# A change to a kernel

A Trainium2 kernel in raw Bass. Each change is traced through the code before it is run; then its result is given, and at the end why.

## The kernel

This version passes the check below. Parts that the changes do not touch are left out, as marked.

~~~python
from contextlib import ExitStack
import concourse.bass as bass
from concourse import mybir
ALU = mybir.AluOpType
ACT = mybir.ActivationFunctionType
AX = mybir.AxisListType
F32 = mybir.dt.float32
F32R = mybir.dt.float32r
F16 = mybir.dt.float16
BF16 = mybir.dt.bfloat16
P = 128
EPS = 1e-5
HEADS = 16
MAX_AHEAD = 4
LAG = 3
DMA = 16
def at_least(eng, sem, value):
    if isinstance(value, int) and value <= 0:
        return
    eng.wait_ge(sem, value)
def xattn_ffn(nc, x, ctx, norm_g, norm_b, tnorm_g, tnorm_b, Wq, bq, Wk, bk, Wv, bv,
              U1, V1, b1, U2, V2, b2, out):
    B, T, D = x.shape
    N, L = ctx.shape[1], ctx.shape[2]
    HD = D // HEADS
    RANK, F = V1.shape
    assert D == 512 and RANK == P and HD == 32
    DC, LC, FC = D // P, L // P, F // P
    TB = 512
    TT = TB // P
    BLOCKS = B * T // TB
    PER_B = T // TB
    G = HEADS // 4
    J = 4
    KS = 3 * HD + 2
    VW = HD + 1
    HALF = HEADS // 2
    SCALE = float(HD) ** -0.5
    xf = x.rearrange("b t d -> (b t) d")
    of = out.rearrange("b t d -> (b t) d")
    with ExitStack() as stack:
# ... lines 42 to 45 left out
        def sem(name):
            return stack.enter_context(nc.semaphore(name))
        wq = sb("wq", [P, 2, DC, D], F32R)
        u1 = sb("u1", [P, 2, DC, RANK], F32R)
        v1 = sb("v1", [P, 2, F], F32R)
        u2 = sb("u2", [P, 2, FC, RANK], F32R)
        v2 = sb("v2", [P, 2, D], F32R)
        bqs = sb("bqs", [P, DC])
        b1s = sb("b1s", [P, FC])
        q_bias = sb("q_bias", [P, DC])
        b2_all = sb("b2_all", [P, D])
# ... lines 57 to 60 left out
        xn = sb("xn", [P, TT, D])
        ytmp = sb("ytmp", [P, 2, D])
        y_half = [ytmp[:, tt // 2, D // 2 * (tt % 2):D // 2 * (tt % 2 + 1)] for tt in range(TT)]
        xt = sb("xt", [P, 2, DC, TB], F32R)
# ... lines 65 to 67 left out
        qs = sb("qs", [P, J, G, TB], F32R)
# ... lines 69 to 71 left out
        ks = sb("ks", [KS, J, G, N], F32R)
        kbd = sb("kbd", [P, G, J * N], F32R)
        vs = sb("vs", [N, HEADS, 3, VW], BF16)
        mv1 = sb("mv1", [P, TT, 2])
        ln1 = sb("ln1", [P, 6, TT])
        st2 = sb("st2", [P, TT, 2, 6])
        st1 = st2[:, :, 1, :]
# ... lines 79 to 84 left out
        pair = [psum(f"pair{i}") for i in range(2)]
        sc = [psum(f"sc{i}") for i in range(2)]
        dv = [psum(f"dv{i}") for i in range(4)]
        score_banks = [sc[0], pair[0], sc[1]]
        q_banks = [pair[1], pair[0], pair[1], dv[3]]
        hidden_banks = [sc[0], sc[1], pair[0]]
        t2_banks = [sc[0], sc[1], dv[0], dv[1]]
        t1_banks = [pair[0], sc[0], sc[1], pair[1]]
        k_dram = nc.dram_tensor("k_dram", (2, P, G, B, N), F32, kind="Internal").ap()
        v_dram = nc.dram_tensor("v_dram", (B, N, HEADS * 3 * VW), BF16, kind="Internal").ap()
        raw = pw[:, :, :].rearrange("p a f -> p (a f)").bitcast(F32)
        offset = [0]
        def stage(rows, cols, parts):
            a = raw[:, offset[0]:offset[0] + rows * cols].rearrange("p (c n) -> p c n", c=rows)
            offset[0] += rows * cols
            return a
        wq_raw = stage(DC, D, P)
        wk_raw = stage(LC, D, P)
        wv_raw = stage(LC, D, P)
        v2_raw = stage(1, D, P)
        u1_raw = stage(DC, RANK, P)
        u2_raw = stage(FC, RANK, P)
        v1_raw = x1[:, :, :].rearrange("p t d -> p (t d)")
        qflat = ql[:, :, :].rearrange("p g t -> p (g t)")
# ... lines 109 to 129 stand in the diff
        ph_done = sem("ph_done")
        pl_even = sem("pl_even"); pl_odd = sem("pl_odd")
        st1_part = sem("st1_part"); st1_done = sem("st1_done"); ln1_step = sem("ln1_step")
        norm1 = sem("norm1")
        rinv_done = sem("rinv_done"); x1_half = sem("x1_half"); x1_sum = sem("x1_sum"); tables_in = sem("tables_in")
        st2_part = sem("st2_part"); st2_done = sem("st2_done"); ln2_step = sem("ln2_step")
        norm2_act = sem("norm2_act"); norm2_dve = sem("norm2_dve"); x1_b2 = sem("x1_b2")
        h_hi = sem("h_hi"); h_even = sem("h_even"); h_odd = sem("h_odd")
        u2_done = sem("u2_done")
        m_red = sem("m_red"); m_hi = sem("m_hi"); m_lo = sem("m_lo")
        dve_waited = sem("dve_waited"); pool_waited = sem("pool_waited")
        LN1_STEPS, LN2_STEPS = 9, 6
# ... lines 142 to 147 stand in the diff
                if has_next:
                    p0 = PROLOGUE_PAIR + 14 * k
                    self.q = [p0, p0 + 1, p0 + 2, p0 + 7]
                    self.t2, self.pu1 = p0 + 3, p0 + 8
                    self.pu2 = p0 + 10 if has_x else p0 + 9
                    self.t1 = [p0 + 9, p0 + 11, p0 + 12, p0 + 13]
                    self.x_use = p0 - DC
# ... lines 155 to 159 left out
                self.v2 = d0 + 28 if has_next else d0 + 8
                self.sb, self.v1 = 32 * k, 32 * k + 16
# ... lines 162 to 171 left out
        T1_FIRST, Q_FIRST, T1_SECOND = 0, 4, 8
        block = stack.enter_context(nc.Block())
        @block.sync
        def _(sp):
            def tokens(ap, j):
                return ap[bass.ds(j * TB, TB), :].rearrange("(t p) d -> p t d", p=P)
            def load_keys(batch):
                for row, part in ((0, 0), (HD, 0), (2 * HD, 1)):
                    for j in range(J):
                        sp.dma_start(ks[row:row + HD, j].bitcast(F32),
                                     k_dram[part, HD * j:HD * (j + 1), :, bass.ds(batch, 1), :]
                                     .rearrange("d g b n -> d g (b n)")).then_inc(ks_in, DMA)
            def load_diagonal(batch):
                for j in range(J):
                    sp.dma_start(kbd[HD * j:HD * (j + 1), :, N * j:N * (j + 1)].bitcast(F32),
                                 k_dram[0, HD * j:HD * (j + 1), :, bass.ds(batch, 1), :]
                                 .rearrange("d g b n -> d g (b n)")).then_inc(kbd_in, DMA)
            def stack_q(a, b, low_in):
                for row, part, done in ((HD, ql, low_in), (0, qh, q_in), (2 * HD, qh, q_in)):
                    for j in range(J):
                        sp.dma_start(qs[row:row + HD, j, a:b].bitcast(F32),
                                     part[HD * j:HD * (j + 1), a:b].bitcast(F32)).then_inc(done, DMA)
            def stack_max():
                for part in range(2):
# ... lines 196 to 241 stand in the diff
                    load_diagonal((k + 1) // PER_B)
                    sp.wait_ge(sc_full, t.sb + HEADS)
                    load_keys((k + 1) // PER_B)
                    sp.wait_ge(dv_full, t.pv + 2 * TT)
                    sp.dma_start(vs[:].rearrange("n h i w -> n (h i w)"),
                                 v_dram[bass.ds((k + 1) // PER_B, 1)].rearrange("b n f -> (b n) f")
                                 ).then_inc(vs_in, DMA)
                    sp.wait_ge(pair_lo, t.q[1] + 1)
                    stack_q(0, G // 2, ql_in)
                if t.has_x:
                    sp.wait_ge(pair_full, t.t2 + DC)
                    sp.dma_start(xn[:], tokens(xf, k + 2)).then_inc(x_in, DMA)
                if t.has_next:
                    sp.wait_ge(pair_lo, t.q[G - 1] + 1)
                    stack_q(G // 2, G, ql_last_in)
                    sp.wait_ge(dv_free, t.mt + TT)
                    stack_max()
                sp.wait_ge(dv_free, t.v2 + TT)
# ... lines 260 to 263 left out
        def _(pe):
# ... lines 265 to 274 left out
            def turn_x(bank, c, tiles=range(TT)):
                for tt in tiles:
                    mm = pe.transpose(bank[:, P * tt:P * (tt + 1)], xn[:, tt, P * c:P * (c + 1)], ident[:])
                return mm
            def project_q(use, g, c, bank, x_use):
                if g == 0:
                    pe.wait_ge(pair_lo, x_use + c + 1)
                mm = three(bank[:], lambda i: wq[:, i, c, P * g:P * (g + 1)],
                           lambda i: xt[:, i, c, :], c == 0, c == DC - 1)
                if c == DC - 1:
                    mm.then_inc(pair_full, 1)
            def max_pass(use, s):
                g, tt = divmod(s, TT)
                bank = dv_bank(use + s, s)
                pe.matmul(bank[:, 0:J * N], qh[:, g, P * tt:P * (tt + 1)], kbd[:, g, :],
                          start=True, stop=True).then_inc(dv_full, 1)
            def turn_max(use, blk):
                pe.wait_ge(m_lo, blk + 1)
                at_least(pe, dv_free, use - 3)
                for tt in range(TT):
                    mm = pe.transpose(dv[0][0:2 * HEADS, P * tt:P * (tt + 1)], msp[:, tt, :], ident[:])
                mm.then_inc(dv_full, TT)
            def scores(t, h):
                g, j = divmod(h, J)
                if t.has_next and h < 3:
                    chunk = (None, 2, None)[h] if t is first else (1, 0, 2)[h]
                    if chunk is not None:
                        pe.wait_ge(pair_lo, t.x_use + chunk + 1)
# ... lines 303 to 311 stand in the diff
                          start=True, stop=True).then_inc(sc_full, 1)
            def weights_values(t, half, tt, h):
                o = dv[tt][:, VW * (h - HALF * half):VW * (h - HALF * half + 1)]
                w = [pw[0:N, i, TB * h + P * tt:TB * h + P * (tt + 1)] for i in range(2)]
                terms = [(0, 0), (0, 1), (0, 2), (1, 0), (1, 1)]
                for n, (i, v) in enumerate(terms):
                    mm = pe.matmul(o, w[i], vs[:, h, v, :], start=(n == 0), stop=(n == len(terms) - 1))
                return mm
            def weights_ready(t, h):
                pe.wait_ge(pl_odd if h % 2 else pl_even, HALF * t.k + h // 2 + 1)
            def output_rows(t, tt):
                if t.has_next and tt == TT - 1:
                    pe.wait_ge(dv_free, t.mt + TT)
                three(dv[(tt + 1) % TT][:], lambda i: mid[:, i, P * tt:P * (tt + 1)], lambda i: v2[:, i, :],
                      True, True).then_inc(dv_full, 1)
            pe.wait_ge(consts, 1)
            pe.wait_ge(setup_step, 1)
            for c in range(LC):
# ... lines 330 to 373 stand in the diff
                    scores(t, h)
                    if h < HALF:
                        if t.has_next and h % 2:
                            if h == 1:
                                pe.wait_ge(pair_lo, t.x_use + DC)
                            project_q(t.q[0], 0, h // 2, q_banks[0], t.x_use)
                    else:
# ... lines 381 to 385 left out
                        for tt in range(TT):
                            mm = weights_values(t, 0, tt, h - HALF)
                            if h == HEADS - 1:
                                mm.then_inc(dv_full, 1)
                if t.has_next:
                    pe.wait_ge(sc_done, t.sb + HEADS - 2)
                    for c in range(DC):
                        project_q(t.q[1], 1, c, q_banks[1], t.x_use)
                for tt in range(TT):
                    for h in range(HALF, HEADS):
# ... lines 396 to 399 left out
                        mm = weights_values(t, 1, tt, h)
                    mm.then_inc(dv_full, 1)
                if t.has_next:
                    pe.wait_ge(pair_lo, t.q[0] + 1)
                    for c in range(DC):
# ... lines 405 to 408 left out
                pe.wait_ge(sc_done, t.sb + HEADS)
                pe.wait_ge(dv_free, t.pv + TT + 2)
                pe.wait_ge(norm2_act, t.norm2)
                for c in range(DC):
                    turn_x(t2_banks[c], c, range(0, TT // 2))
                if t.has_next:
                    project_q(t.q[3], 3, 2, q_banks[3], t.x_use)
                pe.wait_ge(norm2_dve, t.norm2)
                for c in range(DC):
                    turn_x(t2_banks[c], c, range(TT // 2, TT)).then_inc(pair_full, 1)
# ... lines 419 to 425 stand in the diff
                mm.then_inc(pair_full, 1)
                if t.has_next:
                    pe.wait_ge(kbd_in, DMA * KBD_DMAS * (k + 2))
                    for s in range(MAX_AHEAD):
                        if s == 2:
                            pe.wait_ge(pair_lo, t.q[G - 1] + 1)
                        max_pass(t.sa, s)
                pe.wait_ge(pair_lo, t.pu1 + 1)
                for s in range(FC + LAG):
                    if s < FC:
                        if s >= 3:
                            pe.wait_ge(sc_done, t.v1 + s - 2)
                        three(hidden_banks[s % 3][:], lambda i: v1[:, i, P * s:P * (s + 1)], lambda i: mid[:, i, :],
                              True, True).then_inc(sc_full, 1)
                        if t.has_next and s + MAX_AHEAD < TT * G:
                            if s + MAX_AHEAD == (G - 1) * TT:
                                pe.wait_ge(pair_hi, t.q[G - 1] + 1)
                            max_pass(t.sa, s + MAX_AHEAD)
                    if s >= LAG:
# ... lines 445 to 448 left out
                        mm = three(acc[:], lambda i: u2[:, i, f, :], lambda i: x1t[:, i, f % 4, :],
                                   f == 0, f == FC - 1)
                        mm.then_inc(u2_done if f < FC - 1 else pair_full, 1)
                    if t.has_x and s == FC + LAG - 2:
                        pe.wait_ge(norm1, TT * (k + 3))
                        pe.wait_ge(sc_done, t.v1 + FC - 1)
                        turn_x(t1_banks[0], 0).then_inc(pair_full, 1)
                if t.has_next:
                    turn_max(t.mt, k + 1)
                if t.has_x:
                    for c in range(1, 3):
                        pe.wait_ge(sc_done, t.v1 + FC)
                        turn_x(t1_banks[c], c).then_inc(pair_full, 1)
                pe.wait_ge(pair_lo, t.pu2 + 1)
                for tt in range(TT):
                    output_rows(t, tt)
                    if t.has_x and tt == 0:
                        turn_x(t1_banks[DC - 1], DC - 1).then_inc(pair_full, 1)
            run(pe, body)
        @block.scalar
        def _(act):
            def high(use, bank, o, bias=None):
                act.wait_ge(pair_full, use + 1)
                if bias is None:
                    act.activation(o, bank[:], ACT.Copy).then_inc(pair_hi, 1)
                else:
                    act.activation(o, bank[:], ACT.Identity, bias=bias).then_inc(pair_hi, 1)
# ... lines 476 to 492 stand in the diff
            def body(t):
                k = t.k
                for h in range(HEADS):
                    act.wait_ge(sc_full, t.sb + h + 1)
                    at_least(act, pl_odd if h % 2 else pl_even, HALF * k + (h - 4) // 2 + 1)
                    ins = act.activation(pt[:, h % 4, :], score_banks[h % 3][0:N, :], ACT.Exp)
                    if h % 4 == 0:
# ... lines 500 to 506 stand in the diff
                    high(t.q[1], q_banks[1], qh[:, 1, :], q_bias[:, 1:2])
                act.wait_ge(ln2_step, LN2_STEPS * k + 4)
                for tt in range(2):
                    act.activation(xn[:, tt, :], x1[:, tt, :], ACT.Identity, bias=ln2[:, 3, tt:tt + 1],
                                   scale=ln2[:, 1, tt:tt + 1]).then_inc(norm2_act, 1)
                if t.has_next:
                    high(t.q[2], q_banks[2], qh[:, 2, :], q_bias[:, 2:3])
                for c in range(DC):
                    high(t.t2 + c, t2_banks[c], x1t[:, 0, c, :])
                if t.has_next:
                    high(t.q[3], q_banks[3], qh[:, 3, :], q_bias[:, 3:4])
                high(t.pu1, pair[0], mid[:, 0, :])
                if t.has_next:
                    act.wait_ge(ql_in, DMA * QL_DMAS * (k + 2))
# ... lines 521 to 527 stand in the diff
                                         bias=b1s[:, f:f + 1])
                    if f % 2 == 0:
                        ins = act.activation(x1t[:, 0, f % 4, :], hidden_banks[f % 3][:], ACT.Gelu_apprx_tanh,
                                             bias=b1s[:, f:f + 1])
                    ins.then_inc(sc_done, 1)
                    if t.has_x and f >= FC - TT:
# ... lines 534 to 541 stand in the diff
                if t.has_next:
                    load_table(ACT.Exp, 2 * k + 2)
                if t.has_x:
                    for c in range(1, DC):
                        high(t.t1[c], t1_banks[c], xt[:, 0, c, :])
            run(act, body)
        @block.vector
        def _(dve):
            def low(use, bank, o, hi, bias=None):
                dve.wait_ge(pair_hi, use + 1)
                if bias is None:
                    dve.tensor_tensor(o, bank[:], hi.bitcast(F32), ALU.subtract).then_inc(pair_lo, 1)
                else:
                    dve.scalar_tensor_tensor(out=o, in0=bank[:], scalar=bias, in1=hi.bitcast(F32),
                                             op0=ALU.add, op1=ALU.subtract).then_inc(pair_lo, 1)
            def stats(src, st, mv, part, done, n):
                for tt in range(TT):
                    ins = dve.bn_stats(st[:, tt, :], src[:, tt, :])
                ins.then_inc(part, 1)
                dve.wait_ge(part, n + 1)
                dve.nop().then_inc(dve_waited, 1)
                for tt in range(TT):
                    ins = dve.bn_aggr(mv[:, tt, :], st[:, tt, :])
                ins.then_inc(done, 1)
            def reduce_max(use, s):
                g, tt = divmod(s, TT)
                dve.wait_ge(dv_full, use + s + 1)
                o = mneg[:, tt, :].rearrange("p (j g) -> p j g", j=J)[:, :, g]
                dve.tensor_reduce(o, dv[s % 4][:, 0:J * N].rearrange("p (j n) -> p j n", j=J), AX.X, ALU.max,
                                  negate=True).then_inc(dv_free, 1)
            def split_max(blk, use):
                dve.wait_ge(dv_free, use)
                hi, lo = msp[:, :, 0:HEADS], msp[:, :, HEADS:2 * HEADS]
                dve.tensor_copy(hi.bitcast(F32R), mneg).then_inc(m_hi, 1)
                dve.wait_ge(m_hi, blk + 1)
                dve.tensor_tensor(lo.bitcast(F32R), mneg, hi, ALU.subtract).then_inc(m_lo, 1)
            def save_max(blk, use):
# ... lines 579 to 586 stand in the diff
            ins.then_inc(ctx_stats, 1)
            dve.wait_ge(ctx_stats, 1)
            for b in range(B):
                ins = dve.bn_aggr(mv2[0:N, b, :], st2[0:N, b, 0, :])
            ins.then_inc(ctx_stats, 1)
            dve.wait_ge(ctx_coef, 2)
            for b in range(B):
# ... lines 594 to 659 stand in the diff
                dve.wait_ge(dv_full, use + tt + 1)
                dve.tensor_tensor(x1[:, tt, :], dv[(tt + 1) % TT][:], x1[:, tt, :], ALU.add).then_inc(dv_free, 1)
            def divide(t, half, tt):
                bank = dv[tt][:, 0:HALF * VW].rearrange("p (h w) -> p h w", w=VW)
                u = TT * half + tt
                dve.wait_ge(dv_full, t.pv + u + 1)
                dve.reciprocal(rinv[:, tt % 2, :], bank[:, :, HD]).then_inc(rinv_done, 1)
                dve.wait_ge(rinv_done, 2 * TT * t.k + u + 1)
                dve.tensor_tensor(y_half[tt].rearrange("p (h d) -> p h d", d=HD), bank[:, :, 0:HD],
                                  rinv[:, tt % 2, :].unsqueeze(2).to_broadcast([P, HALF, HD]),
                                  ALU.mult).then_inc(dv_free, 1)
            def body(t):
                k = t.k
                for h in range(HEADS):
                    if h % 4:
                        dve.wait_ge(sc_done, t.sb + h + 1)
                        hi, lo = (pw[0:N, i, TB * h:TB * (h + 1)] for i in range(2))
                        dve.tensor_copy(hi, pt[:, h % 4, :]).then_inc(ph_done, 1)
                        if h % 2:
                            dve.wait_ge(ph_done, PH * k + 3 * (h // 4) + h % 4)
                            dve.tensor_tensor(lo, pt[:, h % 4, :], hi, ALU.subtract).then_inc(pl_odd, 1)
# ... lines 681 to 684 left out
                for tt in range(TT + 1):
# ... lines 686 to 691 left out
                    if tt:
                        done = tt - 1
                        dve.wait_ge(x1_sum, TT * k + done + 1)
                        ins = dve.bn_stats(st2[:, done, 1, :], x1[:, done, D // 2:D])
                        if done % 2:
# ... lines 697 to 699 left out
                            for i in (done - 1, done):
                                ins = dve.bn_aggr(mv2[:, i, :], st2[:, i, :, :])
# ... lines 702 to 716 left out
                for f in range(FC):
# ... lines 718 to 728 left out
                    if t.has_x:
                        if f == 1:
                            dve.wait_ge(x_in, DMA * (k + 3))
                        if 1 <= f < 1 + TT:
                            ins = dve.bn_stats(st1[:, f - 1, :], xn[:, f - 1, :])
                        if f == TT:
                            ins.then_inc(st1_part, 1)
                        if f == 1 + TT:
                            dve.wait_ge(st1_part, k + 3)
                            dve.nop().then_inc(dve_waited, 1)
                            for tt in range(TT):
                                ins = dve.bn_aggr(mv1[:, tt, :], st1[:, tt, :])
# ... lines 741 to 756 left out
        def _(pool):
            def coefficients1(n, part=None):
                mean, var = mv1[:, :, 0], mv1[:, :, 1]
                s = LN1_STEPS * n
                if part in (None, 0):
                    coefficients1_first(var, s)
                if part in (None, 1):
                    coefficients1_second(var, s)
                if part in (None, 2):
                    coefficients1_third(mean, s)
# ... lines 767 to 781 left out
            def coefficients1_third(mean, s):
# ... lines 783 to 789 left out
                pool.wait_ge(ln1_step, s + 9)
            def normalise(tt):
                pool.nop().then_inc(pool_waited, 1)
                pool.tensor_scalar(xn[:, tt, :], xn[:, tt, :], ln1[:, 4, tt:tt + 1], ln1[:, 5, tt:tt + 1],
                                   ALU.mult, ALU.add).then_inc(norm1, 1)
            def residual(t, half, tt):
                pool.wait_ge(dv_free, t.pv + TT * half + tt + 1)
                part = x1[:, tt, D // 2 * half:D // 2 * (half + 1)]
                pool.tensor_tensor(part, part, y_half[tt], ALU.add).then_inc(x1_sum if half else x1_half, 1)
            def coefficients2(t, half):
# ... lines 800 to 802 left out
                pool.nop().then_inc(pool_waited, 1)
                pool.tensor_scalar(ln2[:, 0, a:b], mv2[:, a:b, 1], EPS, 1.0, ALU.add, ALU.mult).then_inc(ln2_step, 1)
                pool.wait_ge(ln2_step, s + 1)
                pool.tensor_tensor(ln2[:, 1, a:b], ln2[:, 0, a:b], mhalf[:, a:b], ALU.pow).then_inc(ln2_step, 1)
                if half == 0:
                    pool.wait_ge(ln2_step, s + 2)
                    pool.tensor_tensor(ln2[:, 2, a:b], mv2[:, a:b, 0], ln2[:, 1, a:b], ALU.mult).then_inc(ln2_step, 1)
                    pool.wait_ge(ln2_step, s + 3)
                    pool.nop().then_inc(pool_waited, 1)
                    pool.tensor_scalar(ln2[:, 3, a:b], ln2[:, 2, a:b], -1.0, 0.0, ALU.mult,
                                       ALU.add).then_inc(ln2_step, 1)
            pool.memset(mhalf[:], -0.5)
            pool.memset(ident[:], 0.0).then_inc(const_step, 1)
# ... lines 816 to 844 stand in the diff
                    if h % 4:
                        pool.wait_ge(ph_done, PH * k + 3 * (h // 4) + h % 4)
                    else:
                        pool.wait_ge(sc_done, t.sb + h + 1)
                    hi, lo = (pw[0:N, i, TB * h:TB * (h + 1)] for i in range(2))
                    pool.tensor_tensor(lo, pt[:, h % 4, :], hi, ALU.subtract).then_inc(pl_even, 1)
# ... lines 851 to 858 left out
                for n in range(FC // 2):
                    f = 2 * n
                    pool.wait_ge(sc_done, t.v1 + f + 1)
                    pool.tensor_tensor(x1t[:, 1, f % 4, :], ql[:, f % 4, :], x1t[:, 0, f % 4, :].bitcast(F32),
                                       ALU.subtract).then_inc(h_even, 1)
                    if n in (0, 1, 2, 5):
                        tt = min(n, TT - 1)
                        if n == 0:
                            pool.wait_ge(norm2_act, t.norm2)
                            pool.wait_ge(norm2_dve, t.norm2)
                            if t is first:
                                pool.wait_ge(row_in, DMA * 2)
# ... lines 871 to 900 left out
~~~

## The check

Each version is built for the chip and then run in the instruction-level simulator with its race detector on. The run must end, and the outputs must be finite and agree with the reference within bounds. A version can fail by a data race, a semaphore race, a deadlock, NaN or inf, wrong values, a read of memory that it has not written, or a refusal by the build. The simulator fills memory that was never written with NaN and refuses most reads of bytes that still belong to an earlier tile.

## Change 1, to the kernel above

~~~diff
--- before.py
+++ after.py
@@ -109,21 +109,24 @@
         c_raw = qflat[0:N, 0:B * L].rearrange("p (b l) -> p b l", b=B)
         c_nrm = qflat[0:N, B * L:2 * B * L].rearrange("p (b l) -> p b l", b=B)
         c_t = ytmp[:, 1, 0:LC * B * N].rearrange("p (c n) -> p c n", c=LC)
+        other = raw[0:N, DC * D:DC * D + HEADS * 3 * VW // 2]
+        v_other = other.bitcast(BF16).rearrange("n (h i w) -> n h i w", h=HEADS, i=3)
+        vf = raw[0:N, DC * D + HEADS * 3 * VW // 2:DC * D + HEADS * 3 * VW // 2 + D]
         vecs = 2 * B * L
         ng, nb, tg, tb, bks = (qflat[:, vecs + 4 * i:vecs + 4 * i + n] for i, n in enumerate((DC, DC, LC, LC, DC)))
         kf = ytmp[:, 0, 0:B * N]
-        k_hl = [qs[:, g, 0:2, 0:B * N] for g in range(G)]
+        k_hl = qs[:, 0:G, 0:2, 0:B * N]
         bv_all = b2_all[0:N, :]
         x_in = sem("x_in"); x1_in = sem("x1_in"); out_done = sem("out_done")
-        ctx_in = sem("ctx_in"); vec_in = sem("vec_in"); row_in = sem("row_in")
-        wq_in = sem("wq_in"); wkv_in = sem("wkv_in"); v1_in = sem("v1_in"); ffn_in = sem("ffn_in")
+        ctx_in = sem("ctx_in"); kv_vec_in = sem("kv_vec_in"); vec_in = sem("vec_in"); row_in = sem("row_in")
+        wq_in = sem("wq_in"); wk_in = sem("wk_in"); wv_in = sem("wv_in"); v1_in = sem("v1_in"); ffn_in = sem("ffn_in")
         k_saved = sem("k_saved"); v_saved = sem("v_saved")
         ks_in = sem("ks_in"); kbd_in = sem("kbd_in"); vs_in = sem("vs_in")
         q_in = sem("q_in"); ql_in = sem("ql_in"); ql_last_in = sem("ql_last_in"); m_in = sem("m_in")
         consts = sem("consts"); cleared = sem("cleared"); const_step = sem("const_step")
         setup_pe = sem("setup_pe"); setup_dve = sem("setup_dve"); setup_step = sem("setup_step")
         ctx_stats = sem("ctx_stats"); ctx_coef = sem("ctx_coef")
-        w_hi = sem("w_hi"); w_lo = sem("w_lo"); wq_hi = sem("wq_hi"); wq_lo = sem("wq_lo")
+        w_hi = sem("w_hi"); w_lo = sem("w_lo"); u2_lo = sem("u2_lo"); wq_hi = sem("wq_hi"); wq_lo = sem("wq_lo")
         pair_full = sem("pair_full"); pair_hi = sem("pair_hi"); pair_lo = sem("pair_lo")
         sc_full = sem("sc_full"); sc_done = sem("sc_done")
         dv_full = sem("dv_full"); dv_free = sem("dv_free")
@@ -142,6 +145,7 @@
         PH = HEADS - HEADS // 4
         PROLOGUE_PAIR, PROLOGUE_DV = 3 * 4, TT * G + TT
         Q_DMAS, QL_DMAS, K_DMAS, KBD_DMAS = 4 * J, J, 3 * J, J
+        Q_FIRST_DMAS = 2 * J
         class Turn:
             def __init__(self, k, has_next=True, has_x=True):
                 self.k, self.has_next, self.has_x = k, has_next, has_x
@@ -196,46 +200,53 @@
                     sp.dma_start(qs[3 * HD + part:3 * HD + part + 1].bitcast(F32)
                                  .rearrange("p j g t -> p (j g) t"),
                                  mrow[HEADS * part:HEADS * (part + 1), :]).then_inc(m_in, DMA)
+            sp.dma_start(c_raw, ctx.rearrange("b n l -> n b l")).then_inc(ctx_in, DMA)
+            for dst, src in ((tg, tnorm_g), (tb, tnorm_b), (bks, bk)):
+                sp.dma_start(dst, src).then_inc(kv_vec_in, DMA)
+            sp.dma_start(wk_raw, Wk.rearrange("(c p) n -> p c n", p=P)).then_inc(wk_in, DMA)
             sp.dma_start(xn[:], tokens(xf, 0)).then_inc(x_in, DMA)
-            sp.dma_start(c_raw, ctx.rearrange("b n l -> n b l")).then_inc(ctx_in, DMA)
-            for dst, src in ((ng, norm_g), (nb, norm_b), (tg, tnorm_g), (tb, tnorm_b), (bqs[:], bq),
-                             (bks, bk), (b1s[:], b1)):
+            for dst, src in ((ng, norm_g), (nb, norm_b), (bqs[:], bq), (b1s[:], b1)):
                 sp.dma_start(dst, src).then_inc(vec_in, DMA)
             sp.dma_start(wq_raw, Wq.rearrange("(c p) n -> p c n", p=P)).then_inc(wq_in, DMA)
-            sp.dma_start(wk_raw, Wk.rearrange("(c p) n -> p c n", p=P)).then_inc(wkv_in, DMA)
-            sp.dma_start(wv_raw, Wv.rearrange("(c p) n -> p c n", p=P)).then_inc(wkv_in, DMA)
+            sp.dma_start(wv_raw, Wv.rearrange("(c p) n -> p c n", p=P)).then_inc(wv_in, DMA)
             sp.dma_start(bv_all, bv.rearrange("(a d) -> a d", a=1).to_broadcast([N, D])).then_inc(row_in, DMA)
             sp.dma_start(u1_raw, U1.rearrange("(c p) n -> p c n", p=P)).then_inc(ffn_in, DMA)
             sp.dma_start(v2_raw[:, 0, :], V2).then_inc(ffn_in, DMA)
             sp.dma_start(u2_raw, U2.rearrange("(c p) n -> p c n", p=P)).then_inc(ffn_in, DMA)
             sp.dma_start(v1_raw, V1).then_inc(v1_in, DMA)
-            for g in range(G):
-                sp.wait_ge(setup_dve, LC + 1 + g + 1)
-                for part in range(2):
-                    sp.dma_start(k_dram[part, :, g].rearrange("p b n -> p (b n)"),
-                                 k_hl[g][:, part, :].bitcast(F32)).then_inc(k_saved, DMA)
+            sp.wait_ge(setup_dve, LC + G)
+            sp.wait_ge(cleared, 2)
+            for j in range(J):
+                sp.dma_start(kbd[HD * j:HD * (j + 1), :, N * j:N * (j + 1)].bitcast(F32),
+                             k_hl[HD * j:HD * (j + 1), :, 0, 0:N].bitcast(F32)).then_inc(kbd_in, DMA)
             sp.wait_ge(pair_full, T1_FIRST + DC)
             sp.dma_start(xn[:], tokens(xf, 1)).then_inc(x_in, DMA)
-            sp.wait_ge(k_saved, DMA * 2 * G)
-            sp.wait_ge(cleared, 2)
-            load_diagonal(0)
-            load_keys(0)
+            for row, part in ((0, 0), (HD, 0), (2 * HD, 1)):
+                for j in range(J):
+                    sp.dma_start(ks[row:row + HD, j].bitcast(F32),
+                                 k_hl[HD * j:HD * (j + 1), :, part, 0:N].bitcast(F32)).then_inc(ks_in, DMA)
+            for part in range(2):
+                sp.dma_start(k_dram[part].rearrange("p g b n -> p g (b n)"),
+                             k_hl[:, :, part, :].bitcast(F32)).then_inc(k_saved, DMA)
             sp.wait_ge(pair_lo, Q_FIRST + G)
-            stack_q(0, G // 2, ql_in)
-            stack_q(G // 2, G, ql_last_in)
-            for n, b in enumerate(reversed(range(B))):
-                sp.wait_ge(setup_dve, LC + 1 + G + n + 1)
-                sp.dma_start(v_dram[b], vs[:].rearrange("n h i w -> n (h i w)")).then_inc(v_saved, DMA)
-            sp.dma_start(b2_all[:], b2.rearrange("(a d) -> a d", a=1).to_broadcast([P, D])).then_inc(row_in, DMA)
+            sp.wait_ge(kbd_in, DMA * KBD_DMAS)
+            sp.wait_ge(ks_in, DMA * K_DMAS)
+            sp.wait_ge(k_saved, DMA * 2)
+            stack_q(0, G, ql_in)
+            sp.wait_ge(setup_dve, LC + G + 1 + 1)
+            sp.dma_start(v_dram[1], v_other.rearrange("n h i w -> n (h i w)")).then_inc(v_saved, DMA)
             sp.wait_ge(dv_free, PROLOGUE_DV)
             stack_max()
+            sp.wait_ge(setup_dve, LC + G + 1 + B)
+            sp.dma_start(v_dram[0], vs[:].rearrange("n h i w -> n (h i w)")).then_inc(v_saved, DMA)
+            sp.dma_start(b2_all[:], b2.rearrange("(a d) -> a d", a=1).to_broadcast([P, D])).then_inc(row_in, DMA)
             def body(t):
                 k = t.k
                 if t is not first:
                     sp.wait_ge(out_done, DMA * k)
                 else:
                     sp.wait_ge(v_saved, DMA * B)
-                    sp.wait_ge(w_lo, 4)
+                    sp.wait_ge(w_lo, 3)
                 sp.dma_start(x1[:], tokens(xf, k)).then_inc(x1_in, DMA)
                 if t.has_next:
                     sp.wait_ge(dv_full, t.pv)
@@ -303,9 +314,9 @@
                 at_least(pe, sc_done, t.sb + h - 2)
                 bank = score_banks[h % 3]
                 if h == 0:
-                    pe.wait_ge(q_in, DMA * Q_DMAS * (t.k + 1))
+                    pe.wait_ge(q_in, DMA * (Q_DMAS * t.k + Q_FIRST_DMAS))
                     pe.wait_ge(ql_in, DMA * QL_DMAS * (t.k + 1))
-                    pe.wait_ge(ql_last_in, DMA * QL_DMAS * (t.k + 1))
+                    at_least(pe, ql_last_in, DMA * QL_DMAS * t.k)
                     pe.wait_ge(m_in, DMA * 2 * (t.k + 1))
                     pe.wait_ge(ks_in, DMA * K_DMAS * (t.k + 1))
                 pe.matmul(bank[0:N, :], ks[:, j, g, :], qs[0:KS, j, g, :],
@@ -330,44 +341,49 @@
                 for b in range(B):
                     mm = pe.transpose(dv[c][:, N * b:N * (b + 1)], c_nrm[:, b, P * c:P * (c + 1)], ident[0:N, 0:N])
                 mm.then_inc(setup_pe, 1)
-            pe.wait_ge(wq_in, DMA)
-            pe.wait_ge(vec_in, DMA * 7)
-            for g in range(G):
-                for c in range(DC):
-                    mm = pe.matmul(dv[3][:, g:g + 1], wq_raw[:, c, P * g:P * (g + 1)], nb[:, c:c + 1],
-                                   start=(c == 0), stop=(c == DC - 1))
-            mm.then_inc(setup_pe, 1)
-            pe.wait_ge(wkv_in, DMA * 2)
+            pe.wait_ge(wk_in, DMA)
             pe.wait_ge(setup_dve, LC)
             for g in range(G):
                 for c in range(LC):
                     mm = pe.matmul((pair + sc)[g][:, 0:B * N], wk_raw[:, c, P * g:P * (g + 1)], c_t[:, c, :],
                                    start=(c == 0), stop=(c == LC - 1))
                 mm.then_inc(setup_pe, 1)
+            pe.wait_ge(wq_in, DMA)
+            pe.wait_ge(vec_in, DMA * 4)
+            for g in range(G):
+                for c in range(DC):
+                    mm = pe.matmul(dv[3][:, g:g + 1], wq_raw[:, c, P * g:P * (g + 1)], nb[:, c:c + 1],
+                                   start=(c == 0), stop=(c == DC - 1))
+            mm.then_inc(setup_pe, 1)
             pe.wait_ge(norm1, TT)
-            pe.wait_ge(setup_dve, LC + 1 + 2)
+            pe.wait_ge(setup_dve, LC + 2)
             for c in range(DC):
                 turn_x(pair_bank(T1_FIRST + c, c), c).then_inc(pair_full, 1)
+            pe.wait_ge(wv_in, DMA)
+            pe.wait_ge(setup_dve, LC + G)
+            for b in reversed(range(B)):
+                for c in range(LC):
+                    mm = pe.matmul(sc[b][0:N, :], c_t[:, c, N * b:N * (b + 1)], wv_raw[:, c, :],
+                                   start=(c == 0), stop=(c == LC - 1))
+                mm.then_inc(setup_pe, 1)
             pe.wait_ge(wq_lo, 1)
             for g in range(G):
                 for c in range(DC):
                     if c == 0:
                         pair_bank(Q_FIRST + g, g)
                     project_q(Q_FIRST + g, g, c, pair[g % 2], T1_FIRST)
-            for n, b in enumerate(reversed(range(B))):
-                for c in range(LC):
-                    mm = pe.matmul(dv[n][0:N, :], c_t[:, c, N * b:N * (b + 1)], wv_raw[:, c, :],
-                                   start=(c == 0), stop=(c == LC - 1))
-                mm.then_inc(setup_pe, 1)
             pe.wait_ge(pair_hi, Q_FIRST + G)
             pe.wait_ge(kbd_in, DMA * KBD_DMAS)
-            pe.wait_ge(setup_dve, LC + 1 + G + B)
             for s in range(TT * G):
                 max_pass(0, s)
+            turn_max(TT * G, 0)
             pe.wait_ge(norm1, TT * 2)
             for c in range(DC):
                 turn_x(pair_bank(T1_SECOND + c, c), c).then_inc(pair_full, 1)
-            turn_max(TT * G, 0)
+            pe.wait_ge(w_lo, 2)
+            pe.wait_ge(u2_lo, 1)
+            pe.wait_ge(v_saved, DMA)
+            pe.wait_ge(setup_dve, LC + G + 1 + B)
             def body(t):
                 k = t.k
                 for h in range(HEADS):
@@ -419,7 +435,7 @@
                 if t.has_next:
                     project_q(t.q[3], 3, 3, q_banks[3], t.x_use)
                 if t is first:
-                    pe.wait_ge(w_lo, 4)
+                    pe.wait_ge(w_lo, 3)
                 for c in range(DC):
                     pe.wait_ge(pair_lo, t.t2 + c + 1)
                     mm = three(pair[0][:], lambda i: u1[:, i, c, :], lambda i: x1t[:, i, c, :], c == 0, c == DC - 1)
@@ -476,17 +492,32 @@
             def load_table(func, n):
                 at_least(act, tables_in, n)
                 act.activation(tables[:], mhalf[:, 0:1], func).then_inc(tables_in, 1)
+            def normalise(tt):
+                act.activation(xn[:, tt, :], xn[:, tt, :], ACT.Identity, bias=ln1[:, 5, tt:tt + 1],
+                               scale=ln1[:, 4, tt:tt + 1]).then_inc(norm1, 1)
+            act.wait_ge(wq_in, DMA)
+            act.wait_ge(vec_in, DMA * 4)
+            for c in range(DC):
+                act.activation(wq[:, 0, c, :], wq_raw[:, c, :], ACT.Identity, scale=ng[:, c:c + 1]).then_inc(wq_hi, 1)
+            act.wait_ge(ln1_step, LN1_STEPS)
+            for tt in range(TT // 2, TT):
+                normalise(tt)
+            for c in range(DC):
+                high(T1_FIRST + c, pair[c % 2], xt[:, 0, c, :])
             act.wait_ge(ffn_in, DMA * 3)
             act.copy(u1[:, 0], u1_raw).then_inc(w_hi, 1)
             act.copy(v2[:, 0], v2_raw[:, 0, :]).then_inc(w_hi, 1)
-            act.copy(u2[:, 0], u2_raw).then_inc(w_hi, 1)
-            act.wait_ge(v1_in, DMA)
-            act.copy(v1[:, 0], v1_raw).then_inc(w_hi, 1)
-            for c in range(DC):
-                high(T1_FIRST + c, pair[c % 2], xt[:, 0, c, :])
-            act.wait_ge(setup_dve, LC + 1)
+            act.wait_ge(setup_dve, LC + G + 1)
             for g in range(G):
                 high(Q_FIRST + g, pair[g % 2], qh[:, g, :], q_bias[:, g:g + 1])
+                if g == 0:
+                    act.copy(u2[:, 0], u2_raw).then_inc(w_hi, 1)
+                if g == 1:
+                    act.wait_ge(v1_in, DMA)
+                    act.copy(v1[:, 0], v1_raw).then_inc(w_hi, 1)
+            act.wait_ge(ln1_step, LN1_STEPS * 2)
+            for tt in range(TT // 2, TT):
+                normalise(tt)
             for c in range(DC):
                 high(T1_SECOND + c, pair[c % 2], xt[:, 0, c, :])
             load_table(ACT.Exp, 0)
@@ -500,7 +531,7 @@
                         ins = act.activation(pw[0:N, 0, TB * h:TB * (h + 1)], score_banks[h % 3][0:N, :], ACT.Exp)
                     ins.then_inc(sc_done, 1)
                     if t.has_next and h == 7:
-                        act.wait_ge(q_in, DMA * Q_DMAS * (k + 1))
+                        act.wait_ge(q_in, DMA * (Q_DMAS * k + Q_FIRST_DMAS))
                         high(t.q[0], q_banks[0], qh[:, 0, :], q_bias[:, 0:1])
                 load_table(ACT.Gelu_apprx_tanh, 2 * k + 1)
                 if t.has_next:
@@ -521,7 +552,7 @@
                 for f in range(FC):
                     act.wait_ge(sc_full, t.v1 + f + 1)
                     if t.has_next and f == G // 2:
-                        act.wait_ge(ql_last_in, DMA * QL_DMAS * (k + 2))
+                        act.wait_ge(ql_last_in, DMA * QL_DMAS * (k + 1))
                     if f >= 4:
                         act.wait_ge(u2_done, (FC - 1) * k + f - 3)
                     ins = act.activation(ql[:, f % 4, :], hidden_banks[f % 3][:], ACT.Gelu_apprx_tanh,
@@ -534,8 +565,7 @@
                         if f == FC - TT:
                             act.wait_ge(ln1_step, LN1_STEPS * (k + 3))
                         tt = f - (FC - TT)
-                        act.activation(xn[:, tt, :], xn[:, tt, :], ACT.Identity, bias=ln1[:, 5, tt:tt + 1],
-                                       scale=ln1[:, 4, tt:tt + 1]).then_inc(norm1, 1)
+                        normalise(tt)
                 if t.has_x:
                     high(t.t1[0], t1_banks[0], xt[:, 0, 0, :])
                 high(t.pu2, pair[1], mid[:, 0, :])
@@ -579,8 +609,6 @@
                 at_least(dve, m_in, DMA * 2 * blk)
                 dve.wait_ge(dv_full, use + TT)
                 dve.tensor_copy(mrow, dv[0][0:2 * HEADS, :]).then_inc(dv_free, TT)
-            dve.wait_ge(x_in, DMA)
-            stats(xn, st1, mv1, st1_part, st1_done, 0)
             dve.wait_ge(ctx_in, DMA)
             for b in range(B):
                 ins = dve.bn_stats(st2[0:N, b, 0, :], c_raw[:, b, :])
@@ -594,66 +622,66 @@
                 ins = dve.tensor_scalar(c_nrm[:, b, :], c_raw[:, b, :], mv2[0:N, b, 0:1], ln2[0:N, 1, b:b + 1],
                                         ALU.subtract, ALU.mult)
             ins.then_inc(setup_step, 1)
-            dve.wait_ge(vec_in, DMA * 7)
+            dve.wait_ge(kv_vec_in, DMA * 3)
             for c in range(LC):
                 dve.wait_ge(setup_pe, c + 1)
                 dve.tensor_scalar(c_t[:, c, :], dv[c][:, 0:B * N], tg[:, c:c + 1], tb[:, c:c + 1],
                                   ALU.mult, ALU.add).then_inc(setup_dve, 1)
-            dve.wait_ge(setup_pe, LC + 1)
-            dve.tensor_tensor(q_bias[:], dv[3][:, 0:DC], bqs[:], ALU.add).then_inc(setup_dve, 1)
-            dve.wait_ge(wq_in, DMA)
+            dve.wait_ge(x_in, DMA)
+            stats(xn, st1, mv1, st1_part, st1_done, 0)
+            for g in range(G):
+                dve.wait_ge(setup_pe, LC + g + 1)
+                dve.wait_ge(setup_dve, LC + g)
+                dve.tensor_scalar(kf, (pair + sc)[g][:, 0:B * N], bks[:, g:g + 1], SCALE,
+                                  ALU.add, ALU.mult).then_inc(m_red, 1)
+                dve.wait_ge(m_red, 2 * g + 1)
+                dve.tensor_copy(k_hl[:, g, 0, :], kf).then_inc(m_red, 1)
+                dve.wait_ge(m_red, 2 * g + 2)
+                dve.tensor_tensor(k_hl[:, g, 1, :], kf, k_hl[:, g, 0, :].bitcast(F32), ALU.subtract).then_inc(setup_dve, 1)
             for c in range(DC):
-                ins = dve.tensor_scalar(wq[:, 0, c, :], wq_raw[:, c, :], ng[:, c:c + 1], None, ALU.mult)
-            ins.then_inc(wq_hi, 1)
-            dve.wait_ge(wq_hi, 1)
-            for c in range(DC):
+                dve.wait_ge(wq_hi, c + 1)
                 ins = dve.scalar_tensor_tensor(out=wq[:, 1, c, :], in0=wq_raw[:, c, :], scalar=ng[:, c:c + 1],
                                                in1=wq[:, 0, c, :].bitcast(F32), op0=ALU.mult, op1=ALU.subtract)
             ins.then_inc(wq_lo, 1)
-            for g in range(G):
-                dve.wait_ge(setup_pe, LC + 1 + g + 1)
-                dve.wait_ge(setup_dve, LC + 1 + g)
-                dve.tensor_scalar(kf, (pair + sc)[g][:, 0:B * N], bks[:, g:g + 1], SCALE,
-                                  ALU.add, ALU.mult).then_inc(m_red, 1)
-                dve.wait_ge(m_red, 2 * g + 1)
-                dve.tensor_copy(k_hl[g][:, 0, :], kf).then_inc(m_red, 1)
-                dve.wait_ge(m_red, 2 * g + 2)
-                dve.tensor_tensor(k_hl[g][:, 1, :], kf, k_hl[g][:, 0, :].bitcast(F32), ALU.subtract).then_inc(setup_dve, 1)
+            dve.wait_ge(setup_pe, LC + G + 1)
+            dve.tensor_tensor(q_bias[:], dv[3][:, 0:DC], bqs[:], ALU.add).then_inc(setup_dve, 1)
+            def values(b):
+                n = B - 1 - b
+                step = [2 * G + 6 * n]
+                def ordered(ins):
+                    ins.then_inc(m_red, 1)
+                    step[0] += 1
+                    dve.wait_ge(m_red, step[0])
+                if n == 0:
+                    dve.wait_ge(row_in, DMA)
+                    dve.wait_ge(cleared, 3)
+                dve.wait_ge(setup_pe, LC + G + 1 + n + 1)
+                ordered(dve.tensor_tensor(vf, sc[b][0:N, :], bv_all, ALU.add))
+                rest = vf.rearrange("n (h d) -> n h d", h=HEADS)
+                for i in range(3):
+                    part = (vs if b == 0 else v_other)[:, :, i, 0:HD]
+                    ordered(dve.tensor_copy(part, rest))
+                    if i < 2:
+                        ordered(dve.tensor_tensor(rest, rest, part, ALU.subtract))
+                dve.nop().then_inc(setup_dve, 1)
             for c in range(DC):
                 low(T1_FIRST + c, pair[c % 2], xt[:, 1, c, :], xt[:, 0, c, :])
             for g in range(G):
                 low(Q_FIRST + g, pair[g % 2], ql[:, g, :].bitcast(F32R), qh[:, g, :], q_bias[:, g:g + 1])
-            dve.wait_ge(row_in, DMA)
-            dve.wait_ge(cleared, 3)
-            step = 2 * G
-            for n, b in enumerate(reversed(range(B))):
-                vf = ytmp[0:N, 0, :].rearrange("n (h d) -> n h d", h=HEADS)
-                if n:
-                    dve.wait_ge(v_saved, DMA * n)
-                dve.wait_ge(setup_pe, LC + 1 + G + n + 1)
-                dve.tensor_tensor(ytmp[0:N, 0, :], dv[n][0:N, :], bv_all, ALU.add).then_inc(m_red, 1)
-                step += 1
-                dve.wait_ge(m_red, step)
-                for i in range(3):
-                    part = vs[:, :, i, 0:HD]
-                    dve.tensor_copy(part, vf).then_inc(m_red, 1)
-                    step += 1
-                    dve.wait_ge(m_red, step)
-                    if i < 2:
-                        dve.tensor_tensor(vf, vf, part, ALU.subtract).then_inc(m_red, 1)
-                        step += 1
-                        dve.wait_ge(m_red, step)
-                dve.nop().then_inc(setup_dve, 1)
-            dve.wait_ge(x_in, DMA * 2)
-            dve.wait_ge(norm1, TT)
-            stats(xn, st1, mv1, st1_part, st1_done, 1)
+                if g == 0:
+                    values(1)
+                if g == 2:
+                    dve.wait_ge(w_hi, 3)
+                    dve.tensor_tensor(u2[:, 1], u2_raw, u2[:, 0].bitcast(F32), ALU.subtract).then_inc(u2_lo, 1)
             for s in range(TT * G):
                 reduce_max(0, s)
             split_max(0, TT * G)
+            dve.wait_ge(x_in, DMA * 2)
+            stats(xn, st1, mv1, st1_part, st1_done, 1)
+            save_max(0, TT * G)
+            values(0)
             for c in range(DC):
                 low(T1_SECOND + c, pair[c % 2], xt[:, 1, c, :], xt[:, 0, c, :])
-            save_max(0, TT * G)
-            dve.wait_ge(w_lo, 4)
             def output_rows(blk, use, tt):
                 if tt == 0:
                     dve.wait_ge(x1_b2, TT * (blk + 1))
@@ -816,29 +844,32 @@
             pool.wait_ge(const_step, 1)
             pool.affine_select(out=ident[:], in_=ident[:], compare_op=ALU.not_equal, fill=1.0, base=0,
                                pattern=[[-1, P]], channel_multiplier=1).then_inc(consts, 1)
+            pool.memset(kbd[:].bitcast(F32), 0.0).then_inc(cleared, 1)
+            pool.wait_ge(cleared, 1)
+            pool.memset(ks[3 * HD:KS].bitcast(F32), 1.0).then_inc(cleared, 1)
             pool.wait_ge(ctx_stats, 2)
             pool.tensor_scalar(ln2[0:N, 0, 0:B], mv2[0:N, 0:B, 1], EPS, 1.0, ALU.add, ALU.mult).then_inc(ctx_coef, 1)
             pool.wait_ge(ctx_coef, 1)
             pool.tensor_tensor(ln2[0:N, 1, 0:B], ln2[0:N, 0, 0:B], mhalf[0:N, 0:B], ALU.pow).then_inc(ctx_coef, 1)
             pool.wait_ge(st1_done, 1)
             coefficients1(0)
-            for tt in range(TT):
+            for tt in range(TT // 2):
                 normalise(tt)
-            pool.memset(kbd[:].bitcast(F32), 0.0).then_inc(cleared, 1)
-            pool.wait_ge(cleared, 1)
-            pool.memset(ks[3 * HD:KS].bitcast(F32), 1.0).then_inc(cleared, 1)
             pool.wait_ge(cleared, 2)
             pool.memset(vs[:, :, 0, HD:VW], 1.0)
+            pool.wait_ge(setup_pe, LC + G)
+            pool.memset(v_other[:, :, 0, HD:VW], 1.0)
+            pool.memset(v_other[:, :, 1:3, HD:VW], 0.0)
             pool.memset(vs[:, :, 1:3, HD:VW], 0.0).then_inc(cleared, 1)
-            for n, (w, w_raw) in enumerate(((u1, u1_raw), (v2, v2_raw[:, 0, :]), (u2, u2_raw), (v1, v1_raw))):
+            for n, (w, w_raw) in enumerate(((u1, u1_raw), (v2, v2_raw[:, 0, :]))):
                 pool.wait_ge(w_hi, n + 1)
                 pool.tensor_tensor(w[:, 1], w_raw, w[:, 0].bitcast(F32), ALU.subtract).then_inc(w_lo, 1)
-                if n == 1:
-                    pool.wait_ge(st1_done, 2)
-                    coefficients1(1)
-                    pool.wait_ge(pair_full, T1_FIRST + DC)
-                    for tt in range(TT):
-                        normalise(tt)
+            pool.wait_ge(st1_done, 2)
+            coefficients1(1)
+            for tt in range(TT // 2):
+                normalise(tt)
+            pool.wait_ge(w_hi, 4)
+            pool.tensor_tensor(v1[:, 1], v1_raw, v1[:, 0].bitcast(F32), ALU.subtract).then_inc(w_lo, 1)
             def body(t):
                 k = t.k
                 for h in range(0, HEADS, 2):
~~~

### Trace

1. Hunks in order.
   - Names: `v_other` and `vf` move into `raw`, `k_hl` becomes one view of `qs`, and new semaphores `kv_vec_in`, `wk_in`, `wv_in`, `u2_lo` appear.
   - `Q_FIRST_DMAS = 2 * J`.
   - SP prologue: loads reordered, K copied SBUF to SBUF into `kbd` and `ks`, one `stack_q(0, G, ql_in)`, `v_dram[1]` saved from `v_other` and `v_dram[0]` from `vs`.
   - PE: `scores` thresholds, K before q bias, value matmuls into `sc`, new waits before `body`, `w_lo` 3.
   - ACT: makes `wq` high and normalises half of the tokens.
   - DVE: statistics, `values(b)` and the `u2` low half move.
   - Pool: early clears, `v_other` padding, only `u1`, `v2`, `v1` low halves.

2. Bytes of `raw`. `wq_raw` is floats 0..2047 and `wk_raw` starts at 2048. `other` takes 16*3*33/2 = 792 floats, 2048..2839; `vf` is 2840..3351. Does `vf` hit `wv_raw`? LC is not printed. With LC = 3, `wk_raw` runs to 3583 and contains both. With LC = 2, `wv_raw` starts at 3072 and overlaps. Even then, `values(1)` follows `low(Q_FIRST + 0)`, which needs `pair_hi`, which needs the `pair_full` of a projection queued on PE after both value products. The Trainium skill's TensorE page says matmuls complete in program order, so `wv_raw` has been read. `wk_raw` is finished at `setup_pe` LC + G, which Pool awaits before `v_other[:, :, 0, HD:VW]` is set to 1.0.

3. Counts of `setup_dve`: LC from `c_t`, G from K, 1 from `q_bias`, then `values(1)` and `values(0)`: LC+G+2 and LC+G+3. SP waits for LC+G+1+1 and LC+G+1+B; B is 2, as the two saves and `DMA * B` require. `setup_pe` goes LC, LC+G, LC+G+1, then two values, and `values` waits LC+G+1+n+1. `m_red` is 2G = 8, then 1+3+2 = 6 per call: 8 to 14 to 20, which fits `2 * G + 6 * n`. All agree.

4. Vectors. DVE no longer waits on `vec_in`, yet reads `bqs` and `ng`. `q_bias` waits `setup_pe` LC+G+1, after PE's `pe.wait_ge(vec_in, DMA * 4)`. The low `wq` waits `wq_hi` c+1, after ACT's same wait. `tg`, `tb`, `bks` stand behind `kv_vec_in` 48. Each wait takes every increment issued on its semaphore.

5. Normalisation. `norm1` now comes from Pool (tt 0, 1) and ACT (tt 2, 3). Can round two help meet the first wait of 4? `st1_done` 2 needs `x_in` 32, whose DMA waits `pair_full` 4, which PE reaches after `norm1` 4. It cannot. The same chain protects `ln1` and `mv1`, so the removed DVE wait on `norm1` is covered by `x_in`.

6. PSUM. K uses pair[0], pair[1], sc[0], sc[1]; `turn_x` waits `setup_dve` LC+2, value products wait LC+G. `dv[3]` holds the q bias; `max_pass` comes after `pair_hi` Q_FIRST+G, whose ACT producer awaited `setup_dve` LC+G+1, so DVE has read `dv[3]`. `score_banks` may overwrite `sc` only after PE's LC+G+1+B wait. No bank is contested here.

7. Q stacking. Prologue gives `q_in` 8 DMAs, each body that has a next one 16: 8, 24, 40. The waits are 16k+8. `ql_in` is 4(k+1). `ql_last_in` is 0, 4, 8 against PE's 4k and ACT's 4(k+1). Before `stack_q(0, G, ql_in)` overwrites `qs`, SP waits `kbd_in`, `ks_in` and `k_saved` 32, so every reader of `k_hl` is finished.

8. Progress. DVE after Q0 needs `cleared` 3 from Pool, which needs only K products and the first norm. DVE after Q2 needs `w_hi` 3, given by ACT after Q0. PE's `turn_max` needs `m_lo`, and DVE runs `split_max` before `stats(..., 1)`. ACT's second `normalise` needs `ln1_step` 18, from Pool after `w_lo` 2. No cycle appears.

9. Operands. ACT's `scale=ng[:, c:c + 1]` is a per-partition scalar, which ScalarE accepts. Pool touches only SBUF. The K DMAs have [32, G, N] on both sides, with partitions in dim 0. All legal.

10. Reuse of `pw` by the first body. ACT's first write of `pw` follows `sc_full`, hence PE's new waits. `u1_raw` and `v2_raw` are covered by `w_lo` 2, `u2_raw` by `u2_lo` 1, `vf` by `setup_dve`. The source `v_other` is read by a DMA, for which PE has `pe.wait_ge(v_saved, DMA)`. Is 16 proof that this DMA is finished?

11. Increments of `v_saved`:
   - `sp.dma_start(v_dram[1], v_other...).then_inc(v_saved, DMA)` after `setup_dve` LC+G+2.
   - `sp.dma_start(v_dram[0], vs...).then_inc(v_saved, DMA)` after `dv_free` 20, `stack_max()` issue, and `sp.wait_ge(setup_dve, LC + G + 1 + B)`.

   SP never waits on `v_saved` between them; its only such wait is `DMA * B` in the first body. Both may be in flight. The Trainium skill's DMA page warns that a DMA's completion is up to 16 separate increments and that two in-flight DMAs sharing a semaphore can fill an intermediate threshold before the first has landed; completion is not FIFO per issuing engine either.

12. Does some other chain hold the second DMA back until PE has passed its wait? The second needs `values(0)`. On DVE that stands before `low(T1_SECOND + c, ...)`. PE reaches the `v_saved` wait only after four `turn_x` on two pair banks. The body of `pair_bank` is left out; if it waits for bank release, PE even needs `values(0)` to be finished first. Either way `values(0)` depends on no PE instruction after the `v_saved` wait, so SP may issue the second save before that wait is met. Nor does DVE wait for the first save: the removed `dve.wait_ge(v_saved, DMA * n)` once stood between the two saves, and here separate buffers replace it without ordering the increments.

13. So value 16 can be made by a mixture of the two saves' increments while `v_other` is still being read. The following `setup_dve` wait adds nothing about that read. Whether or not `pw` is then written over `v_other`, the ambiguous wait itself comes first.

14. Remaining: `x1` load waits `w_lo` 3, covering `v1_raw`; `b2` overwrites `bv_all` after `values(0)`. `row_in` 16 is met only by `bv`, as `b2` is issued later than that wait's consumer. `w_lo`, `w_hi`, `wq_hi` each have a single producing engine.

15. Weighing: the wait on `v_saved` at 16 with two unordered DMAs of 16 is present on the ordering graph whatever the timing. Deadlock, shape and bank suspicions were closed. The forecast is a semaphore race on `v_saved`, at PE's wait before the body.

Verdict before the run: it fails with a semaphore race (chance of passing: 10 in 100).

### Result

The version failed with a semaphore race.

~~~text
SemaphoreRace: PE (I-556) waits for semaphore $113 v_saved >= 16, which can be met by SP (I-108) (incremented it to 16) and also by SP (I-113) (incremented it to 32): on hardware the wait may pass after either.
~~~

## Trying a fix

Step 11 found this fault. I-108 is the `v_dram[1]` save reaching 16, I-113 the `v_dram[0]` save reaching 32, and I-556 PE's `pe.wait_ge(v_saved, DMA)`. The repair must order the second save after the first one's completion; SP issues both, so one SP wait does it.

~~~diff
--- before.py
+++ after.py
@@ -239,4 +239,5 @@
             stack_max()
             sp.wait_ge(setup_dve, LC + G + 1 + B)
+            sp.wait_ge(v_saved, DMA)
             sp.dma_start(v_dram[0], vs[:].rearrange("n h i w -> n (h i w)")).then_inc(v_saved, DMA)
             sp.dma_start(b2_all[:], b2.rearrange("(a d) -> a d", a=1).to_broadcast([P, D])).then_inc(row_in, DMA)
~~~

SP issues the `v_dram[0]` save only after all 16 increments of the first, so these alone make PE's threshold, and `v_other` has then been read. The first save needs nothing from SP after the new wait, so no cycle forms, and the total stays 32 for `DMA * B`. The separate buffers and the order of `values` are kept. The remaining risk is a second race in the many other moved waits, or in left-out lines, that this message hid. Chance of passing: 86 in 100.

The patched version passed the check.

The run confirms that holding the second save back removes the race, and no other fault showed; the patched version was not run on a chip. The patch cures the fault: 16 now proves that `v_other` has been read. It gives up the overlap of the two saves. "The repair must order the second save after the first one's completion" is too strong: `pe.wait_ge(v_saved, DMA * B)` would also prove it, at the price of holding PE for both.

## Why change 1 failed

The deciding rule is in the message and in the Trainium skill's DMA page: DMAs sharing a semaphore can fill an intermediate count together, and completion is not FIFO per issuing engine.

The passing kernel also shared `v_saved`, but `dve.wait_ge(v_saved, DMA * n)` held the second value block, and so the second save, until 16 was reached.

By that page PE could go on past this wait while the first save still reads `v_other` (not run).

The trace in hindsight. The forecast was right, by the right cause. Steps 11 and 12 decided it, and both hold. Recounted: `dv_free` 16 + 4 = 20, `m_red` 8, 14, 20, `q_in` 8, 24, 40, `k_saved` 32. Step 2 rests on the value of LC, which is not printed, and tries only 2 and 3; step 12 allows for the left-out body of `pair_bank`. In step 9 the shape [32, G, N] is that of the copies into `kbd` and `ks` only; the two saves to `k_dram` are [128, G, B*N], with partitions in dim 0 as well. The results settle the doubt on `v_saved`.

To carry over. When a change drops a wait that separated two DMAs on one semaphore, as when each save gets its own buffer, check every wait below the total on that semaphore. The later DMA can help meet such a wait unless it is ordered after the wait, or after the increments that the wait counts.
